# A change to a kernel

A Trainium2 kernel in raw Bass. Each change is traced through the code before it is run; then its result is given, and at the end why.

## The inputs

From the reference program:

~~~python
kernel_name = 'mk_decoder_preln_d4_seqx_r8_040d6f'
~~~

The reference program's inputs, by name, type and shape:

~~~text
x: float32 [8, 128, 128]
ctx_1024: float32 [8, 128, 128]
mask_BxS2_bf1: bool [8, 128]
L0_attn_ln_w: float32 [128]
L0_attn_ln_b: float32 [128]
L0_attn_W_in: float32 [128, 512]
L0_attn_conv_w: float32 [256, 1, 4]
L0_attn_conv_b: float32 [256]
L0_attn_W_xproj: float32 [256, 136]
L0_attn_W_dt: float32 [8, 256]
L0_attn_b_dt: float32 [256]
L0_attn_A_log: float32 [256, 64]
L0_attn_D: float32 [256]
L0_attn_W_out: float32 [256, 128]
L0_xattn_W_q: float32 [128, 128]
L0_xattn_W_kv: float32 [128, 256]
L0_xattn_W_c: float32 [128, 128]
L0_ffn_gate_weight: float32 [8, 128]
L0_ffn_w_gate: float32 [8, 64, 128]
L0_ffn_w_up: float32 [8, 64, 128]
L0_ffn_w_down: float32 [8, 128, 64]
L0_ffn_ws_gate: float32 [128, 128]
L0_ffn_ws_up: float32 [128, 128]
L0_ffn_ws_down: float32 [128, 128]
L1_attn_qkv_w: float32 [384, 128]
L1_attn_qkv_b: float32 [384]
L1_attn_proj_w: float32 [128, 128]
L1_attn_proj_b: float32 [128]
L1_attn_rel_pos_emb: float32 [255, 128]
L1_xattn_W: float32 [128, 256]
L1_xattn_b: float32 [128]
L1_ffn_Wg: float32 [128, 16]
L1_ffn_bg: float32 [16]
L1_ffn_bias: float32 [16]
L1_ffn_W1: float32 [16, 128, 256]
L1_ffn_b1: float32 [16, 256]
L1_ffn_W2: float32 [16, 256, 128]
L1_ffn_b2: float32 [16, 128]
L2_attn_wq: float32 [128, 128]
L2_attn_wk: float32 [128, 32]
L2_attn_wv: float32 [128, 32]
L2_attn_wo: float32 [128, 128]
L2_xattn_w_sim: float32 [384]
L2_xattn_b_sim: float32 [1]
L2_xattn_W_qv: float32 [512, 128]
L2_xattn_b_qv: float32 [128]
L2_ffn_ln1_w: float32 [128]
L2_ffn_ln1_b: float32 [128]
L2_ffn_ln2_w: float32 [128]
L2_ffn_ln2_b: float32 [128]
L2_ffn_Wqkv: float32 [128, 384]
L2_ffn_bqkv: float32 [384]
L2_ffn_Wo: float32 [128, 128]
L2_ffn_bo: float32 [128]
L2_ffn_gate_W: float32 [128, 8]
L2_ffn_fc1_w: float32 [8, 512, 128]
L2_ffn_fc1_b: float32 [8, 512]
L2_ffn_fc2_w: float32 [8, 128, 512]
L2_ffn_fc2_b: float32 [8, 128]
L3_attn_W_attn: float32 [128, 256]
L3_attn_b_attn: float32 [256]
L3_attn_W_k2: float32 [128, 128]
L3_attn_b_k2: float32 [128]
L3_attn_W_proj: float32 [128, 128]
L3_attn_b_proj: float32 [128]
L3_xattn_Wq: float32 [128, 128]
L3_xattn_bq: float32 [128]
L3_xattn_Wk: float32 [128, 128]
L3_xattn_bk: float32 [128]
L3_xattn_Wv: float32 [128, 128]
L3_xattn_bv: float32 [128]
L3_xattn_Wo: float32 [128, 128]
L3_xattn_bo: float32 [128]
L3_ffn_shared_up: float32 [512, 128]
L3_ffn_shared_gate: float32 [512, 128]
L3_ffn_shared_down: float32 [128, 512]
L3_ffn_routed_up: float32 [7, 512, 128]
L3_ffn_routed_gate: float32 [7, 512, 128]
L3_ffn_routed_down: float32 [7, 128, 512]
L3_ffn_router_w: float32 [7, 128]
~~~

## The kernel

This version passes the check below. Parts that the changes do not touch are left out, as marked.

~~~python
from contextlib import ExitStack
import numpy as np
import concourse.bass as bass
from concourse import mybir
F32 = mybir.dt.float32
BF16 = mybir.dt.bfloat16
U8 = mybir.dt.uint8
U32 = mybir.dt.uint32
I32 = mybir.dt.int32
ACT = mybir.ActivationFunctionType
ALU = mybir.AluOpType
AX = mybir.AxisListType
B, S, D = 8, 128, 128
T = B * S
HALF = 512
H, DH = 16, 8
HG = 4
NG = H // HG
EPS = 1e-5
NEG = -1.0e30
BIG = float(2 ** 30)
INNER, STATE, RANK, TAPS = 256, 64, 8, 4
# ... lines 23 to 29 stand in the diff
    def inc(self, instruction):
        instruction.then_inc(self.sem, 1)
# ... lines 32 to 36 left out
    def done(self, engine, instruction):
        engine.wait_ge(self.sem, self.inc(instruction))
# ... lines 39 to 44 left out
class Tally:
    def __init__(self, sem):
        self.sem, self.n, self.base = sem, 0, 0
    def by(self, n):
        self.n += n
        return n
    def at(self, n):
        return self.base + n
class Ring:
    def __init__(self, sem, depth, spare=0):
        self.sem, self.depth, self.spare = sem, depth, spare
# ... lines 56 to 61 left out
    table, at = {}, 0
    for name, n in name_shapes:
        table[name] = (at, n)
        at += n
    return table, at
# ... lines 67 to 73 stand in the diff
         ("L1a_q", D), ("L1a_k", D), ("L1a_v", D), ("L1a_o", D), ("L1a_bq", 1), ("L1a_bk", 1),
         ("L1x_w1", D), ("L1x_w2", D),
# ... lines 76 to 89 left out
SMALL_AT, SMALL_N = layout(SMALL)
ROWS_AT, ROWS_N = layout(ROWS)
class Model:
    def __init__(self, nc, ctx, dram):
        self.nc, self.dram = nc, dram
        self.n_norm = self.n_attn = self.n_tail = self.n_moe = self.n_route = 0
        def sb(name, shape, dt=F32):
            return ctx.enter_context(nc.sbuf_tensor(name, shape, dt))
        def sem(name):
            return ctx.enter_context(nc.semaphore(name))
        self.X = sb("X", [S, B, D])
# ... lines 101 to 105 left out
        self.mamba_pack = sb("mamba_pack", [128, MAMBA_N])
        self.small_pack = sb("small_pack", [128, SMALL_N])
# ... lines 108 to 110 left out
        self.causalb, self.strictb = sb("causalb", [S, S], BF16), sb("strictb", [S, S], BF16)
        self.flipb = sb("flipb", [S, S], BF16)
# ... lines 113 to 120 stand in the diff
        self.masked_cos, self.masked_sin = sb("masked_cos", [D, B, S]), sb("masked_sin", [D, B, S])
        self.q_mask, self.k_mask = sb("q_mask", [128, T], BF16), sb("k_mask", [128, T], BF16)
# ... lines 123 to 126 left out
        self.stored = sem("stored")
# ... lines 128 to 138 left out
        self.w_loaded = [sem(f"w_loaded{e}") for e in range(2)]
        self.up_done = Ring(sem("up_done"), 2)
# ... lines 141 to 149 left out
        self.sb, self.sem = sb, sem
# ... lines 151 to 158 left out
    def w(self, name, rows=slice(0, 128)):
        for table, pack in ((MAMBA_AT, self.mamba_pack), (SMALL_AT, self.small_pack)):
            if name in table:
                at, n = table[name]
                return pack[rows, at:at + n]
        raise KeyError(name)
    def row(self, name):
        at, n = ROWS_AT[name]
        return self.row_pack[:, at:at + n]
def bcast_mid(ap, n):
    return ap.unsqueeze(1).to_broadcast([ap.shape[0], n, ap.shape[1]])
def bcast_last(ap, n):
    return ap.unsqueeze(2).to_broadcast([ap.shape[0], ap.shape[1], n])
def start_stage(nc, m):
    d = m.dram
    with nc.Block() as block:
        @block.sync
        def _(sp):
            sp.dma_start(m.X[:], d["x"]).then_inc(m.loaded_x, 16)
            sp.dma_start(m.mamba_pack[:], d["mamba"]).then_inc(m.loaded_mamba, 16)
# ... lines 179 to 209 left out
class Norm:
    def __init__(self, nc, m, ctx, src, dst, weight=None, bias=None):
# ... lines 212 to 218 left out
        self.ps = ctx.enter_context(nc.psum_tensor(f"norm_ps{n}", [D, T], F32))
    def emit(self, block, complete=None):
        nc, m, n, src, dst, ps = self.nc, self.m, self.n, self.src, self.dst, self.ps
        stats, mv, ve, rstd, weight, bias = self.stats, self.mv, self.ve, self.rstd, self.weight, self.bias
        HB = B // 2
# ... lines 224 to 272 left out
def project(nc, m, jobs):
    with ExitStack() as ctx:
        ps = [ctx.enter_context(nc.psum_tensor(f"proj_ps{m.n_proj}_{i}", [128, HALF], F32)) for i in range(4)]
# ... lines 276 to 282 left out
        def _(pe):
            for u, (j, half) in enumerate(units):
                weights, sources = jobs[j][1:3]
# ... lines 286 to 292 left out
        def _(act):
            for u, (j, half) in enumerate(units):
                out, weights, sources, bias, func = (*jobs[j], None)[:5]
# ... lines 296 to 305 left out
def attention_inputs(nc, m, parts, v_source=None, v_weight=None, v_bias=None, turn=None, fresh=False):
    call = m.n_proj
    slots = 2 if turn else 4
    units = [(j, half) for j in range(len(parts)) for half in range(2)]
    with ExitStack() as ctx:
        ps = [[ctx.enter_context(nc.psum_tensor(f"in_ps{call}_{i}_{k}", [128, HALF], F32))
# ... lines 312 to 385 left out
def attend(nc, m, QT, KT, O, bias, beside=None):
# ... lines 387 to 389 left out
    UNITS = B * NG
    with ExitStack() as ctx:
        sb = lambda name, shape, dt=F32: ctx.enter_context(nc.sbuf_tensor(f"{name}_a{call}", shape, dt))
        ps = lambda name, shape: ctx.enter_context(nc.psum_tensor(f"{name}{call}", shape, F32))
# ... lines 394 to 400 left out
        PO, back = ps("PO", [128, NG, S]), ps("back", [S, NG, 128])
# ... lines 402 to 413 left out
        def _(pe):
# ... lines 415 to 419 left out
            def score(u):
                g, b = u % NG, u // NG
                rows = slice(32 * g, 32 * g + 32)
# ... lines 423 to 433 left out
            def weigh(u):
                g, b = u % NG, u // NG
                pe.wait_ge(m.pt_copied, U0 + u + 1)
                if g == 0 and b >= 1:
                    pe.wait_ge(m.po_copied, B0 + b)
                for j in range(HG):
                    t = nc.tensor.matmul(PO[32 * j:32 * j + 32, g, :], m.V[:, b, g * HG + j, :], PTs[u % 4][:, j, :],
                                         start=True, stop=True)
                t.then_inc(m.weighed, 1)
# ... lines 443 to 504 left out
        def _(act):
# ... lines 506 to 513 left out
            def evacuate(b):
# ... lines 515 to 517 left out
                nc.scalar.activation(POs[b % 2][:], PO[:], ACT.Copy).then_inc(m.po_copied, 1)
# ... lines 519 to 525 left out
def out_project(nc, m, O, weight, bias_row=None, bias_times=1.0, target=None, norm=None):
    Y = m.X if target is None else target
    n = m.n_tail
    m.n_tail += 1
    with ExitStack() as ctx:
        OT = ctx.enter_context(nc.sbuf_tensor(f"OT{n}", [D, T], F32))
        ps = ctx.enter_context(nc.psum_tensor(f"tail_t{n}", [D, T], F32))
        py = ctx.enter_context(nc.psum_tensor(f"tail_y{n}", [S, B, D], F32))
# ... lines 534 to 538 left out
        halves = [slice(0, HALF), slice(HALF, T)]
# ... lines 540 to 552 left out
        def _(act):
            for half in range(2):
                act.wait_ge(m.proj, base_p + half + 1)
                nc.scalar.activation(OT[:, halves[half]], ps[:, halves[half]], ACT.Copy).then_inc(m.evac, 1)
# ... lines 557 to 567 left out
class EarlyWork:
# ... lines 569 to 572 left out
        self.mask = m.O[:].rearrange("p b d -> p (b d)")
    def emit(self, block):
# ... lines 575 to 592 stand in the diff
            nc.vector.tensor_reduce(table[:], m.rel[:].rearrange("p c (h d) -> p c h d", h=H), AX.X,
                                    ALU.add).then_inc(summed, 1)
# ... lines 595 to 602 left out
        def _(act):
            act.wait_ge(m.loaded_rest, 80)
            nc.scalar.activation(mask, m.mask8[:], ACT.Copy).then_inc(widened, 1)
            act.wait_ge(widened, 1)
            nc.scalar.activation(m.q_mask[0:1, :], mask[0:1, :], ACT.Copy)
            nc.scalar.activation(m.k_mask[0:1, :], mask[0:1, :], ACT.Copy, scale=-BIG)
            act.wait_ge(turned, 1)
# ... lines 610 to 616 stand in the diff
            pool.wait_ge(widened, 1)
            pool.wait_ge(m.loaded_small, 16)
            view = mask.rearrange("p (b s) -> p b s", b=B)
            for out, name in ((m.masked_cos, "rope0c"), (m.masked_sin, "rope0s")):
                nc.gpsimd.tensor_tensor(out[:], view, bcast_mid(m.w(name), B), ALU.mult)
            for out, name in ((m.causalb, "causal"), (m.strictb, "strict"), (m.flipb, "flip")):
                nc.gpsimd.tensor_copy(out[:], m.w(name))
            nc.gpsimd.tensor_scalar(m.not_earlierb[:], m.w("causal"), 0.0, -1.0, ALU.is_gt, ALU.add)
def add_products(nc, m, terms, bias_row=None):
    with ExitStack() as ctx:
        py = ctx.enter_context(nc.psum_tensor(f"sum_y{m.n_proj}", [S, B, D], F32))
# ... lines 628 to 652 left out
        sb = lambda name, shape, dt=F32: outer.enter_context(nc.sbuf_tensor(name, shape, dt))
# ... lines 654 to 663 left out
def mamba_inputs(nc, m, u, gate, delta, du, A, A_pairs, D_order, B2, C2, Cz, du_stored):
    with ExitStack() as ctx:
        sb = lambda name, shape, dt=F32: ctx.enter_context(nc.sbuf_tensor(name, shape, dt))
        ps = lambda name, rows=128: ctx.enter_context(nc.psum_tensor(name, [rows, HALF], F32))
# ... lines 668 to 685 left out
        HB = B // 2
        halves = range(2)
        block = ctx.enter_context(nc.Block())
        @block.sync
        def _(sp):
            for h in halves:
                sp.wait_ge(du_ready, h + 1)
                for c in range(IC):
                    rows = m.dram["du_rows"][h * HB:(h + 1) * HB, c, :, :].rearrange("b r t -> r b t")
# ... lines 695 to 815 left out
def mamba_output(nc, m, gate, y):
    W_out = m.w("W_out").rearrange("p (c n) -> p c n", c=IC)
    with ExitStack() as ctx:
        py = ctx.enter_context(nc.psum_tensor("mamba_y", [S, B, D], F32))
        norm = Norm(nc, m, ctx, m.X, m.XN)
        early = EarlyWork(nc, m, ctx, norm.ps)
        gated = m.sem("mamba_gated")
# ... lines 823 to 848 left out
def scan_block(nc, m, u, delta, du, A_pairs, D_order, B2, C2, Cz, du_stored):
    UNITS, PER, DEEP = B * IC, 8, 3
    TILES = UNITS * PER
    with ExitStack() as ctx:
        sb = lambda name, shape, dt=F32: ctx.enter_context(nc.sbuf_tensor(name, shape, dt))
# ... lines 854 to 862 left out
        Y = ctx.enter_context(nc.psum_tensor("Y", [128, 4, 2, PAIRS], F32))
        YT = ctx.enter_context(nc.psum_tensor("YT", [128, 4, S], F32))
        spread_loaded = [m.sem(f"spread_loaded{k}") for k in range(R)]
        multiplied, decayed, fed, scanned, c_placed, summed, sum_copied, sum_turned, y_copied, zeroed = (
# ... lines 867 to 871 left out
        def _(sp):
            rows = m.dram["du_rows"]
# ... lines 874 to 894 left out
        def _(pe):
# ... lines 896 to 925 left out
            def turn_back(n):
# ... lines 927 to 930 left out
                for j in range(2):
                    rows = slice(64 * j, 64 * j + 64)
# ... lines 933 to 947 left out
        def _(act):
            def place_c(b):
                if b:
                    act.wait_ge(summed, IC * b)
                for j in range(2):
                    rows = slice(64 * j, 64 * j + 64)
# ... lines 954 to 961 left out
            def copy_y(n):
                b, c = n // IC, n % IC
                if n == 0:
                    for stored in du_stored:
                        act.wait_ge(stored, 16 * IC)
                act.wait_ge(sum_turned, n + 1)
                nc.scalar.activation(du[:, c, b * S:(b + 1) * S], YT[:, n % 2, :], ACT.Copy).then_inc(y_copied, 1)
# ... lines 969 to 994 left out
class Route:
    def __init__(self, nc, m, ctx, E, weight, kind, comb, rows=(), onehot=None, ps=None):
        self.nc, self.m, self.E, self.weight, self.kind, self.comb, self.rows = nc, m, E, weight, kind, comb, rows
# ... lines 998 to 1001 left out
        sb = lambda name, shape, dt=F32: ctx.enter_context(nc.sbuf_tensor(f"{name}_r{n}", shape, dt))
        self.val, self.eq = sb("val", [S, B, EP]), sb("eq", [S, B, EP])
        self.best, self.index = sb("best", [S, B, 8]), sb("index", [S, B, 8], U32)
        self.indexf, self.wt, self.tmp = sb("indexf", [S, B, 2]), sb("wt", [S, B, 2]), sb("tmp", [S, B])
        self.ps = ps if ps is not None else ctx.enter_context(nc.psum_tensor(f"logits{n}", [S, B, EP], F32))
    def emit(self, block):
        nc, m, n, E, EP, kind, comb = self.nc, self.m, self.n, self.E, self.EP, self.kind, self.comb
        val, eq, best, index, indexf = self.val, self.eq, self.best, self.index, self.indexf
        wt, tmp, ps = self.wt, self.tmp, self.ps
# ... lines 1011 to 1062 left out
                steps.done(dve, nc.vector.tensor_tensor(out, bcast_mid(m.w("iota16")[:, 0:EP], B),
                                                        bcast_last(indexf[:, :, k], EP), ALU.is_equal))
# ... lines 1065 to 1088 left out
def sparse_stage(nc, m, layer, routed, FC, kind, func, weights, source, rows=(), b2=None, gated=False, last=False,
                 residual=None, affine=None):
    E, EP = routed, 16 if routed > 8 else 8
    NB = E + (2 * T - E) // 128
    GROUPS = [range(q, min(q + 4, NB)) for q in range(0, NB, 4)]
    call = m.n_moe
    m.n_moe += 1
# ... lines 1096 to 1106 stand in the diff
        sem = lambda name: m.tally(name)
        onehot = sb("onehot", [S, EP, 16], BF16)
        seen, place, count = sb("seen", [S, N]), sb("place", [S, EP, 16]), sb("count", [S, EP, 16])
# ... lines 1110 to 1120 stand in the diff
        if gated:
            U = [bank(f"U{i}") for i in range(2)]
            silu = [sb(f"silu{i}", [128, HALF]) for i in range(2)]
            shared = sb("shared", [128, WIDTH])
            shared_hid = [m.pos_bias[:].rearrange("p (c x) s -> p c (x s)", c=FC), sb("shared_hid", [128, FC, HALF])[:]]
# ... lines 1126 to 1130 left out
        begun = sem("begun")
        norm = None if last else Norm(nc, m, ctx, m.X, m.XN)
# ... lines 1133 to 1144 stand in the diff
        rank = turned_ps[0]
        four = lambda t: t[:].rearrange("p (j d) -> p j d", j=4)
        halves = [slice(0, B // 2), slice(B // 2, B)]
        cols = lambda half: slice(half * HALF, (half + 1) * HALF)
        block = ctx.enter_context(nc.Block())
        if residual is not None:
            residual_added = sem("residual_added")
            @block.gpsimd
            def _(pool):
                nc.gpsimd.tensor_tensor(m.X[:], m.X[:], residual[:], ALU.add).then_inc(residual_added.sem, residual_added.by(1))
        route.emit(block)
# ... lines 1156 to 1207 stand in the diff
                pe.wait_ge(slots_loaded[q].sem, slots_loaded[q].at(16))
# ... lines 1209 to 1215 stand in the diff
                u = BESIDE + j
                pe.wait_ge(w_loaded[j % DEEP].sem, w_loaded[j % DEEP].at(16 * (j // DEEP + 1)))
# ... lines 1218 to 1224 stand in the diff
                for fc in range(FC if gated else 0):
                    at = slice(fc * 128, (fc + 1) * 128)
                    t = nc.tensor.matmul(U[u % UPS][:, at], W[j % DEEP][:, F + fc * 128:F + (fc + 1) * 128], x,
                                         start=True, stop=True)
                t.then_inc(up_done.sem, up_done.by(1))
# ... lines 1230 to 1237 stand in the diff
                                         start=(fc == 0), stop=(fc == FC - 1))
                t.then_inc(downed.sem, downed.by(1))
            def shared_up(u):
                half, fc = u // FC, u % FC
                if u >= UPS:
                    pe.wait_ge(hid_ready.sem, hid_ready.at(u - UPS + 1))
                for ps, at in ((G, fc * 128), (U, F + fc * 128)):
                    t = nc.tensor.matmul(ps[u % UPS][:], shared[:, at:at + 128], m.XNT[:, cols(half)], start=True,
                                         stop=True)
                t.then_inc(up_done.sem, up_done.by(1))
            def shared_to_down(half):
# ... lines 1249 to 1254 left out
                t.then_inc(shared_down.sem, shared_down.by(1))
# ... lines 1256 to 1259 left out
            pe.wait_ge(steps.sem, route.onehot_value)
            chosen = onehot[:].rearrange("p e g -> p (e g)")
            nc.tensor.matmul(rank[:, 0:N], m.onesb[:], chosen, start=True, stop=True)
            nc.tensor.matmul(rank[:, N:2 * N], m.not_earlierb[:], chosen, start=True, stop=True).then_inc(ranked.sem, ranked.by(1))
# ... lines 1264 to 1271 left out
            else:
                pe.wait_ge(comb_ready.sem, comb_ready.at(1))
                for b in range(B):
                    t = nc.tensor.transpose(norm.ps[0:EP, b * S:(b + 1) * S], comb[:, b, :], m.w("ident"))
                    if b % 4 == 3:
                        t.then_inc(comb_turned.sem, comb_turned.by(1))
                for b in range(B):
# ... lines 1279 to 1282 left out
                    if b % 4 == 3:
                        t.then_inc(b2_done.sem, b2_done.by(1))
                pe.wait_ge(begun.sem, begun.at(2))
            turn(0)
            for j in range(NB):
# ... lines 1288 to 1298 stand in the diff
                    act.wait_ge(up_done.sem, up_done.at(u + 1))
                    if u >= 2:
                        act.wait_ge(hid_ready.sem, hid_ready.at(u - 1))
                    nc.scalar.activation(silu[u % 2][:], G[u % UPS][:], func).then_inc(acted.sem, acted.by(1))
            else:
                for half in range(2):
                    act.wait_ge(comb_turned.sem, comb_turned.at(half + 1))
                    nc.scalar.activation(combT[:, cols(half)], norm.ps[0:EP, cols(half)], ACT.Copy
                                         ).then_inc(comb_copied.sem, comb_copied.by(1))
                for j in range(NB):
                    act.wait_ge(up_done.sem, up_done.at(j + 1))
                    if j >= HIDS:
                        act.wait_ge(downed.sem, downed.at(j - HIDS + 1))
                    for fc in range(FC):
                        t = nc.scalar.activation(hid[j % HIDS][:, fc, :], G[j % UPS][:, fc * 128:(fc + 1) * 128], func,
                                                 bias=W[j % DEEP][:, down + F + fc:down + F + fc + 1])
                    t.then_inc(acted.sem, acted.by(1))
# ... lines 1316 to 1321 stand in the diff
            steps.done(dve, nc.vector.scalar_tensor_tensor(
                out=count[:], in0=bcast_mid(iota, EP), scalar=128.0, in1=bcast_last(seen3[:, :, 15], 16), op0=ALU.mult,
                op1=ALU.is_lt))
            steps.done(dve, nc.vector.tensor_reduce(blocks[:], count[:], AX.X, ALU.add))
            steps.done(dve, nc.vector.tensor_tensor_scan(ends[:], m.run_on[:, 256:256 + EP], blocks[:], 0.0, ALU.mult,
# ... lines 1327 to 1334 left out
            nc.vector.tensor_copy(slot_i[:], slot[:]).then_inc(placed.sem, placed.by(1))
            steps.done(dve, nc.vector.tensor_tensor(past[:], bcast_last(m.w("iota128")[0:1, 0:NB], EP),
                                                    bcast_mid(ends[0:1, :], NB), ALU.is_ge))
            steps.done(dve, nc.vector.tensor_reduce(expert[:], past[:], AX.X, ALU.add))
            nc.vector.tensor_scalar(expert_i[:], expert[:], float(E - 1), None, ALU.min).then_inc(listed.sem, listed.by(1))
            def gate(u, out):
                dve.wait_ge(acted.sem, acted.at(u + 1))
                nc.vector.tensor_tensor(out, silu[u % 2][:], U[u % UPS][:], ALU.mult).then_inc(hid_ready.sem, hid_ready.by(1))
# ... lines 1343 to 1358 stand in the diff
                source = Y if gated else G
                nc.vector.tensor_tensor(x, x, four(source[half]), ALU.add).then_inc(begun.sem, begun.by(1))
            if gated:
# ... lines 1362 to 1366 left out
            else:
# ... lines 1368 to 1371 left out
                nc.vector.tensor_tensor(comb[:], comb[:], part[:], ALU.add).then_inc(comb_ready.sem, comb_ready.by(1))
# ... lines 1373 to 1377 left out
            for j in range(NB):
                if gated:
                    if j >= HIDS:
                        dve.wait_ge(downed.sem, downed.at(j - HIDS + 1))
# ... lines 1382 to 1399 stand in the diff
                for half in range(2):
# ... lines 1401 to 1403 left out
def ffn0_stage(nc, m):
    C, EC = 5, 4
# ... lines 1406 to 1408 left out
    with ExitStack() as ctx:
        sb = lambda name, shape, dt=F32: ctx.enter_context(nc.sbuf_tensor(f"{name}_f0", shape, dt))
        comb, combT = sb("comb", [S, B, 8]), sb("combT", [128, T])
        hid, up = sb("hid", [128, C, T]), sb("up", [128, C, T])
        wg, wu, wd = (m.w(f"L0f_{k}") for k in "gud")
        at = lambda c: slice(c * 128, (c + 1) * 128)
        hid_ready, spread_done, spread_used = (m.sem(n) for n in ("f0_hidden", "f0_spread", "f0_spread_used"))
        with ExitStack() as inner:
            psum = lambda name: [inner.enter_context(nc.psum_tensor(f"{name}_f0_{i}", [128, HALF], F32))
                                 for i in range(2)]
            G, U, P = psum("G"), psum("U"), psum("P")
            route = Route(nc, m, inner, 8, m.w("L0f_router"), "sigmoid", comb[:])
# ... lines 1421 to 1428 left out
            def _(pe):
                for u, (c, half) in enumerate(units):
# ... lines 1431 to 1435 left out
                    if u == 5:
                        pe.wait_ge(m.dve_steps.sem, route.comb_value)
# ... lines 1438 to 1449 left out
            def _(act):
                for u, (c, half) in enumerate(units):
                    act.wait_ge(m.proj, base_p + u + 1)
                    nc.scalar.activation(hid[:, c, cols(half)], G[u % 2][:], ACT.Silu)
                    nc.scalar.activation(up[:, c, cols(half)], U[u % 2][:], ACT.Copy).then_inc(m.evac, 1)
# ... lines 1455 to 1475 left out
def cross_attention0(nc, m):
    m.V = m.sb("V", [S, B, H, 32])
    m.pos_parts = [m.sb(f"pos_part{k}", [S, H, S], BF16) for k in range(3)]
    with ExitStack() as ctx:
        sb = lambda name, shape, dt=F32: ctx.enter_context(nc.sbuf_tensor(f"{name}_x0", shape, dt))
        QT, KT = sb("QT", [D, T]), sb("KT", [D, T])
        four = lambda a: (lambda half: a[:, half * (B // 2):(half + 1) * (B // 2), :])
# ... lines 1483 to 1490 left out
                m.pool_steps.done(pool, nc.gpsimd.tensor_tensor(m.pos_bias[:], bcast_mid(m.w("causal_flip"), H),
                                                                m.pos_bias[:], ALU.subtract))
# ... lines 1493 to 1502 left out
        sb = lambda name, shape, dt=F32: ctx.enter_context(nc.sbuf_tensor(f"{name}_a1", shape, dt))
# ... lines 1504 to 1513 left out
def ffn1_stage(nc, m):
    sparse_stage(nc, m, "L1f", 16, 2, "softmax_two", ACT.Relu, m.dram["L1f_w"], m.XN,
                 rows=(m.row("L1f_bg"), m.row("L1f_bias")), b2=m.w("L1f_b2", slice(0, 16)))
def attention2(nc, m):
    with ExitStack() as ctx:
        sb = lambda name, shape, dt=F32: ctx.enter_context(nc.sbuf_tensor(f"{name}_a2", shape, dt))
# ... lines 1520 to 1525 left out
def bidirectional2(nc, m):
    with ExitStack() as outer:
        sb = lambda name, shape, dt=F32: outer.enter_context(nc.sbuf_tensor(f"{name}_x2", shape, dt))
# ... lines 1529 to 1533 left out
        steps = m.dve_steps
        halves = [slice(0, HALF), slice(HALF, T)]
# ... lines 1536 to 1634 left out
        sb = lambda name, shape, dt=F32: ctx.enter_context(nc.sbuf_tensor(f"{name}_b2", shape, dt))
# ... lines 1636 to 1645 left out
        sb = lambda name, shape, dt=F32: ctx.enter_context(nc.sbuf_tensor(f"{name}_a3", shape, dt))
# ... lines 1647 to 1672 left out
                nc.vector.scalar_tensor_tensor(out=m.O[:], in0=O2[:], scalar=m.w("row1"), in1=m.O[:], op0=ALU.mult,
                                               op1=ALU.add)
    out_project(nc, m, m.O, m.w("L3a_o"), m.row("L3a_bo"), bias_times=2.0)
def autocorrelation3(nc, m):
    steps = m.dve_steps
    TOP = 4
    with ExitStack() as outer:
        sb = lambda name, shape, dt=F32: outer.enter_context(nc.sbuf_tensor(f"{name}_x3", shape, dt))
# ... lines 1681 to 1684 left out
        indexf, wt, one = sb("indexf", [128, TOP]), sb("wt", [128, TOP]), sb("one", [128, 1])
# ... lines 1686 to 1717 left out
                    steps.done(dve, nc.vector.tensor_scalar(out[:], m.w("iota128"), indexf[:, k:k + 1], wt[:, k:k + 1],
                                                            ALU.is_equal, ALU.mult))
# ... lines 1720 to 1746 left out
def autocorrelation_inputs(nc, m, transforms):
    with ExitStack() as ctx:
# ... lines 1749 to 1760 left out
        def _(pe):
            def linear(k):
                source = m.XNT if k == 0 else m.CT
# ... lines 1764 to 1795 left out
def build(nc, dram, stages):
    with ExitStack() as ctx:
# ... lines 1798 to 1802 left out
        with nc.Block() as block:
            @block.sync
            def _(sp):
                if stages < 3:
                    sp.wait_ge(m.bias_loaded, 16)
                if stages < N_STAGES:
                    for half in range(2):
                        bs = slice(half * (B // 2), (half + 1) * (B // 2))
                        sp.dma_start(dram["out"][:, bs, :], m.X[:, bs, :]).then_inc(m.stored, 16)
                sp.wait_ge(m.stored, 32)
# ... lines 1813 to 1815 left out
def pack(table, total, arrays, rows=128):
    out = np.zeros((rows, total), np.float32)
    for name, (at, n) in table.items():
# ... lines 1819 to 1821 left out
def host_arrays(i):
# ... lines 1823 to 1828 left out
    row, at = 32 * g + 8 * q + 4 * j + r, 64 * j + 32 * (g // 2) + 8 * q + 4 * (g % 2) + r
# ... lines 1830 to 1848 left out
    a["head_mask"] = np.where(p[:, None] // DH % HG == np.arange(HG), -(float(DH) ** -0.5), 0.0).astype(np.float32)
    a["causal"] = np.where(t[None, :] > t[:, None], -NEG, 0.0).astype(np.float32)
    a["flip"], a["causal_flip"] = a["ident"][::-1], a["causal"][::-1]
    a["strict"] = np.where(t[None, :] >= t[:, None], -NEG, 0.0).astype(np.float32)
# ... lines 1853 to 1858 stand in the diff
    a["rope0c"] = np.cos(ang0).T[d // 2]
    a["rope0s"] = np.sin(ang0).T[d // 2] * np.where(d % 2, 1, -1)[:, None]
    w2 = (1.0 / 10000.0 ** (np.arange(DH // 2, dtype=np.float32) / (DH // 2))).astype(np.float32)
    ang2 = np.arange(S, dtype=np.float32)[:, None] * w2
# ... lines 1863 to 1871 left out
    both = np.where((f == 0) | (f == S // 2), 1.0, 2.0)[:, None] / S
# ... lines 1873 to 1879 left out
    halves = p // DH * DH + (d + DH // 2) % DH
# ... lines 1881 to 1916 left out
def big_arrays(i):
# ... lines 1918 to 1922 left out
    out = {
# ... lines 1924 to 1926 left out
        "L2f_w": np.concatenate([i["L2_ffn_fc1_w"].transpose(0, 2, 1),
                                 by_chunks(i["L2_ffn_fc2_w"].transpose(0, 2, 1)),
                                 by_chunks(i["L2_ffn_fc1_b"][:, :, None])], axis=2),
    }
# ... lines 1931 to 1936 stand in the diff
    from concourse.bass_utils import run_bass_kernel_spmd
    i = {k: np.asarray(v) for k, v in inputs.items()}
# ... lines 1939 to 1949 left out
    dram = {name: nc.dram_tensor(name, list(v.shape), mybir.dt.from_np(v.dtype), kind="ExternalInput").ap()
# ... lines 1951 to 1958 stand in the diff
    return np.ascontiguousarray(np.asarray(result.results[0]["out"]).transpose(1, 0, 2))
~~~

## The check

Each version is built for the chip and then run in the instruction-level simulator with its race detector on. The run must end, and the outputs must be finite and agree with the reference within bounds. A version can fail by a data race, a semaphore race, a deadlock, NaN or inf, wrong values, a read of memory that it has not written, or a refusal by the build. The simulator fills memory that was never written with NaN and refuses most reads of bytes that still belong to an earlier tile.

## Change 1, to the kernel above

~~~diff
--- before.py
+++ after.py
@@ -23,7 +23,8 @@
 IC = INNER // 128
 FREQ = S // 2 + 1
 PAIRS, QUADS = 64, 16
-MOST_BLOCKS = 31
+ROW = D + 2
+BLOCKS = {"L1f": 31, "L2f": 23, "L3f": 22}
 class Steps:
     def __init__(self, sem):
         self.sem, self.n, self.i, self.k = sem, 0, None, 0
@@ -67,7 +68,7 @@
 MAMBA = [("ident", 128), ("ln_w", 1), ("ln_b", 1), ("W_in", 2 * INNER), ("conv_w", IC * TAPS), ("conv_b", IC),
          ("W_xproj", IC * (RANK + 4 * STATE)), ("W_dt", INNER), ("b_dt", IC), ("A_log", IC * STATE), ("Dskip", IC),
          ("W_out", IC * D), ("pair_rows", 2 * QUADS), ("order", 128), ("alternate", 128)]
-SMALL = [("head_mask", HG), ("causal", S), ("strict", S), ("flip", S), ("causal_flip", S), ("row1", 1), ("iota16", 16), ("iota128", 128),
+SMALL = [("head_mask", HG), ("causal", S), ("strict", S), ("flip", S), ("causal_flip", S), ("row1", 1), ("iota16", 16), ("iota128", 128), ("numbers", 16),
          ("rope0c", S), ("rope0s", S), ("rope2c", S), ("rope2s", S),
          ("L0x_q", D), ("L0x_qs", D), ("L0x_k", D), ("L0x_ks", D), ("L0x_v", D), ("L0x_o", D),
          ("L0f_router", 8), ("L0f_g", 640), ("L0f_u", 640), ("L0f_d", 640), ("L0f_sel", 512),
@@ -113,8 +114,8 @@
         self.causal = lambda g, b: [(self.identb[:], bcast_mid(self.causalb[:], HG))]
         self.strict = lambda g, b: [(self.identb[:], bcast_mid(self.strictb[:], HG))]
         self.onesb, self.not_earlierb = sb("onesb", [S, S], BF16), sb("not_earlierb", [S, S], BF16)
-        self.zeros, self.run_on = sb("zeros", [128, D]), sb("run_on", [128, 17 * 16])
-        self.slots_zeroed = sem("slots_zeroed")
+        self.run_on = sb("run_on", [128, 17 * 16])
+        self.slots_set = sem("slots_set")
         self.rel = sb("rel", [128, 2, D])
         self.pos_bias = sb("pos_bias", [S, H, S])
         self.mask8 = sb("mask8", [128, T], U8)
@@ -575,18 +576,18 @@
         nc, m, table, tableT, mask, ps = self.nc, self.m, self.table, self.tableT, self.mask, self.ps
         summed, turned, copied, stored = (m.sem(n) for n in ("table_summed", "table_turned", "table_copied",
                                                              "table_stored"))
-        widened, zeros_ready = m.sem("mask_widened"), m.sem("zeros_ready")
+        widened = m.sem("mask_widened")
         tab = m.dram["rel_table"]
         @block.sync
         def _(sp):
-            sp.wait_ge(zeros_ready, 1)
-            sp.dma_start(m.dram["slots_x"].rearrange("(j p) d -> p j d", p=128), bcast_mid(m.zeros[:], MOST_BLOCKS)
-                         ).then_inc(m.slots_zeroed, 16)
             sp.wait_ge(copied, 1)
             sp.dma_start(tab, tableT[:]).then_inc(stored, 16)
             sp.wait_ge(stored, 16)
             sp.dma_start(m.pos_bias[:], bass.AP(tab.tensor, tab.offset, [[1, S], [2 * S, H], [1, S]])
                          ).then_inc(m.bias_loaded, 16)
+            for layer in ("L1f", "L2f", "L3f"):
+                slots = m.dram[f"slots_{layer}"]
+                sp.dma_start(slots, m.dram["slots"][0:slots.shape[0], :]).then_inc(m.slots_set, 16)
         @block.vector
         def _(dve):
             dve.wait_ge(m.loaded_rest, 80)
@@ -610,7 +611,6 @@
             nc.scalar.activation(tableT[:], ps, ACT.Copy).then_inc(copied, 1)
         @block.gpsimd
         def _(pool):
-            nc.gpsimd.memset(m.zeros[:], 0.0).then_inc(zeros_ready, 1)
             nc.gpsimd.memset(m.onesb[:], 1.0)
             m.pool_steps.done(pool, nc.gpsimd.memset(m.run_on[:], 1.0))
             nc.gpsimd.memset(m.run_on[:, 0:16 * 16].rearrange("p (e g) -> p e g", g=16)[:, :, 0], 0.0)
@@ -1096,11 +1096,13 @@
     F = FC * 128
     down = 2 * F if gated else F
     WIDTH = down + F + (0 if gated else FC)
-    DEEP, UPS, HIDS = 3, (2 if gated else 3), 3
+    UPS, HIDS, LAG = (2, 3, 1) if gated else (3, 4, 2)
     TURNS = 2 if gated else 1
+    XTS = 3
     BESIDE = 2 * FC if gated else 0
     N = EP * 16
-    slots_x, slots_y = (m.dram[name][0:NB * 128, :] for name in ("slots_x", "slots_y"))
+    slots = m.dram[f"slots_{layer}"]
+    results = m.dram["results"][0:2 * T + NB * 128, :]
     with ExitStack() as ctx:
         sb = lambda name, shape, dt=F32: ctx.enter_context(nc.sbuf_tensor(f"{name}_s{call}", shape, dt))
         bank = lambda name: ctx.enter_context(nc.psum_tensor(f"{name}_s{call}", [128, HALF], F32))
@@ -1110,11 +1112,14 @@
         blocks, ends, first = sb("blocks", [S, EP]), sb("ends", [S, EP]), sb("first", [S, EP])
         slot, slot_i = sb("slot", [S, 16]), sb("slot_i", [S, 16], I32)
         past, expert, expert_i = sb("past", [1, NB, EP]), sb("expert", [1, NB]), sb("expert_i", [1, NB], I32)
-        W = [sb(f"W{i}", [128, WIDTH]) for i in range(DEEP)]
+        dead = [m.mamba_pack[:, 128:], m.small_pack[:, SMALL_AT["L0x_q"][0]:SMALL_AT[f"{layer}_router"][0]]]
+        W = [space[:, i * WIDTH:(i + 1) * WIDTH] for space in dead for i in range(space.shape[1] // WIDTH)]
+        W += [sb(f"W{i}", [128, WIDTH])[:] for i in range(2)]
+        DEEP = len(W)
         hid = [sb(f"hid{i}", [128, FC, 128]) for i in range(HIDS)]
-        xs, XT = sb("xs", [128, NB, D]), sb("XT", [D, NB * 128])
-        ys = xs
-        back = sb("back", [S, 16, D])
+        rows_out = sb("rows_out", [S, 2, B, ROW])
+        xs, XT = sb("xs", [128, NB, ROW]), [sb(f"XT{i}", [D, HALF]) for i in range(XTS)]
+        back = sb("back", [S, 2, B, D])
         G = [bank(f"G{i}") for i in range(UPS)]
         turned_ps = [bank(f"turned{i}") for i in range(TURNS)]
         Y = [bank(f"Y{i}") for i in range(2)]
@@ -1133,12 +1138,13 @@
         route = Route(nc, m, ctx, E, m.w(f"{layer}_router"), kind, None, rows, onehot,
                       Y[0][:, 0:B * EP].rearrange("p (b e) -> p b e", b=B))
         ranked, placed, listed, scattered = (sem(n) for n in ("ranked", "placed", "listed", "scattered"))
+        numbered, copied_out, weight_set = sem("numbered"), sem("copied_out"), sem("weight_set")
         slots_loaded = [sem(f"slots_loaded{q}_") for q in range(len(GROUPS))]
         w_loaded = [sem(f"w_loaded{i}_") for i in range(DEEP)]
         turned, turned_copied, up_done, acted, hid_ready = (
             sem(n) for n in ("turned", "turned_copied", "up_done", "acted", "hid_ready"))
-        downed, y_copied, y_stored = (sem(n) for n in ("downed", "y_copied", "y_stored"))
-        gathered = [sem(f"gathered{b}_") for b in range(B)]
+        downed, y_weighed, returned = (sem(n) for n in ("downed", "y_weighed", "returned"))
+        brought = [sem(f"brought{half}_") for half in range(2)]
         combined = sem("combined")
         hidden = hid_ready if gated else acted
         steps = m.dve_steps
@@ -1156,52 +1162,50 @@
         @block.sync
         def _(sp):
             def fetch(j):
+                e = sp.value_load(expert_i[0:1, j:j + 1], min_val=0, max_val=E - 1)
                 if j >= DEEP:
                     sp.wait_ge(downed.sem, downed.at(j - DEEP + 1))
-                e = sp.value_load(expert_i[0:1, j:j + 1], min_val=0, max_val=E - 1)
-                sp.dma_start(W[j % DEEP][:], weights[bass.ds(e, 1)].squeeze(0)).then_inc(w_loaded[j % DEEP].sem, w_loaded[j % DEEP].by(16))
-            def store(q):
-                js = GROUPS[q]
-                sp.wait_ge(y_copied.sem, y_copied.at(q + 1))
-                out = slots_y[js[0] * 128:(js[-1] + 1) * 128, :].rearrange("(j p) d -> p j d", p=128)
-                sp.dma_start(out, ys[:, js[0]:js[-1] + 1, :]).then_inc(y_stored.sem, y_stored.by(16))
+                sp.dma_start(W[j % DEEP], weights[bass.ds(e, 1)].squeeze(0)).then_inc(w_loaded[j % DEEP].sem, w_loaded[j % DEEP].by(16))
             if gated:
                 sp.dma_start(shared[:], weights[E]).then_inc(shared_loaded.sem, shared_loaded.by(16))
             sp.wait_ge(listed.sem, listed.at(1))
-            for j in range(DEEP):
+            for j in range(min(DEEP, NB)):
                 fetch(j)
             sp.wait_ge(scattered.sem, scattered.at(16 * 16))
             for q, js in enumerate(GROUPS):
-                rows = slots_x[js[0] * 128:(js[-1] + 1) * 128, :].rearrange("(j p) d -> p j d", p=128)
+                rows = slots[js[0] * 128:(js[-1] + 1) * 128, :].rearrange("(j p) d -> p j d", p=128)
                 sp.dma_start(xs[:, js[0]:js[-1] + 1, :], rows).then_inc(slots_loaded[q].sem, slots_loaded[q].by(16))
-            stored = 0
             for j in range(DEEP, NB):
                 fetch(j)
-                if j % 4 == 3 and j >= 7:
-                    store(stored)
-                    stored += 1
-            for q in range(stored, len(GROUPS)):
-                store(q)
+            sp.wait_ge(returned.sem, returned.at(16 * NB))
+            for half in range(2):
+                for k in range(2):
+                    rows = m.dram["results"][k * T + half * HALF:k * T + (half + 1) * HALF, :]
+                    sp.dma_start(back[:, k, halves[half], :], rows.rearrange("(b t) d -> t b d", t=S)
+                                 ).then_inc(brought[half].sem, brought[half].by(16))
             if last:
                 for half in range(2):
-                    sp.wait_ge(combined.sem, combined.at(4 * half + 4))
+                    sp.wait_ge(combined.sem, combined.at(half + 1))
                     sp.dma_start(m.dram["out"][:, halves[half], :], m.X[:, halves[half], :]).then_inc(m.stored, 16)
         @block.gpsimd
         def _(pool):
-            pool.wait_ge(m.slots_zeroed, 16)
+            nc.gpsimd.tensor_copy(rows_out[:, :, :, D].bitcast(I32), m.w("numbers").rearrange("p (k b) -> p k b", k=2)
+                                  ).then_inc(numbered.sem, numbered.by(1))
+            pool.wait_ge(m.slots_set, 48)
+            pool.wait_ge(numbered.sem, numbered.at(1))
+            pool.wait_ge(copied_out.sem, copied_out.at(2))
+            pool.wait_ge(weight_set.sem, weight_set.at(1))
             pool.wait_ge(placed.sem, placed.at(1))
             for b in range(B):
                 for k in range(2):
                     g = k * B + b
-                    nc.gpsimd.indirect_dma_start(slots_x, bass.IndirectOffsetOnAxis(ap=slot_i[:, g:g + 1], axis=0),
-                                                 source[:, b, :], None).then_inc(scattered.sem, scattered.by(16))
-            pool.wait_ge(y_stored.sem, y_stored.at(16 * len(GROUPS)))
-            for b in range(B):
-                for k in range(2):
-                    g = k * B + b
-                    nc.gpsimd.indirect_dma_start(back[:, g, :], None, slots_y,
-                                                 bass.IndirectOffsetOnAxis(ap=slot_i[:, g:g + 1], axis=0)
-                                                 ).then_inc(gathered[b].sem, gathered[b].by(16))
+                    nc.gpsimd.indirect_dma_start(slots, bass.IndirectOffsetOnAxis(ap=slot_i[:, g:g + 1], axis=0),
+                                                 rows_out[:, k, b, :], None).then_inc(scattered.sem, scattered.by(16))
+            for j in range(NB):
+                pool.wait_ge(y_weighed.sem, y_weighed.at(j + 1))
+                number = xs[:, j, D:D + 1].bitcast(I32)
+                nc.gpsimd.indirect_dma_start(results, bass.IndirectOffsetOnAxis(ap=number, axis=0), xs[:, j, 0:D], None
+                                             ).then_inc(returned.sem, returned.by(16))
         @block.tensor
         def _(pe):
             def turn(q):
@@ -1209,7 +1213,7 @@
                 if q >= TURNS:
                     pe.wait_ge(turned_copied.sem, turned_copied.at(q - TURNS + 1))
                 for j in GROUPS[q]:
-                    t = nc.tensor.transpose(turned_ps[q % TURNS][:, j % 4 * 128:(j % 4 + 1) * 128], xs[:, j, :],
+                    t = nc.tensor.transpose(turned_ps[q % TURNS][:, j % 4 * 128:(j % 4 + 1) * 128], xs[:, j, 0:D],
                                             m.w("ident"))
                 t.then_inc(turned.sem, turned.by(1))
             def up(j):
@@ -1218,7 +1222,7 @@
                 pe.wait_ge(turned_copied.sem, turned_copied.at(j // 4 + 1))
                 if u >= UPS:
                     pe.wait_ge(hidden.sem, hidden.at(u - UPS + 1))
-                x = XT[:, j * 128:(j + 1) * 128]
+                x = XT[j // 4 % XTS][:, j % 4 * 128:(j % 4 + 1) * 128]
                 for fc in range(FC):
                     at = slice(fc * 128, (fc + 1) * 128)
                     t = nc.tensor.matmul(G[u % UPS][:, at], W[j % DEEP][:, at], x, start=True, stop=True)
@@ -1230,8 +1234,8 @@
             def to_down(j):
                 q = j // 4
                 pe.wait_ge(hidden.sem, hidden.at(BESIDE + j + 1))
-                if j % 4 == 0 and q >= 2:
-                    pe.wait_ge(y_copied.sem, y_copied.at(q - 1))
+                if j >= 8:
+                    pe.wait_ge(y_weighed.sem, y_weighed.at(j - 7))
                 for fc in range(FC):
                     t = nc.tensor.matmul(four(Y[q % 2])[:, j % 4, :], hid[j % HIDS][:, fc, :],
                                          W[j % DEEP][:, down + fc * 128:down + (fc + 1) * 128],
@@ -1288,11 +1292,14 @@
                 up(j)
                 if j % 4 == 1 and j // 4 + 1 < len(GROUPS):
                     turn(j // 4 + 1)
-                if j >= 1:
-                    to_down(j - 1)
-            to_down(NB - 1)
+                if j >= LAG:
+                    to_down(j - LAG)
+            for j in range(NB - LAG, NB):
+                to_down(j)
         @block.scalar
         def _(act):
+            for k in range(2):
+                nc.scalar.activation(rows_out[:, k, :, 0:D], source[:], ACT.Copy).then_inc(copied_out.sem, copied_out.by(1))
             m.load_table(act, func)
             if gated:
                 for u in range(BESIDE + NB):
@@ -1316,6 +1323,8 @@
         @block.vector
         def _(dve):
             iota = m.w("iota16")
+            nc.vector.tensor_copy(rows_out[:, :, :, D + 1], route.wt[:].rearrange("p b k -> p k b")
+                                  ).then_inc(weight_set.sem, weight_set.by(1))
             seen3 = seen[:].rearrange("p (e g) -> p e g", g=16)
             dve.wait_ge(ranked.sem, ranked.at(1))
             steps.done(dve, nc.vector.tensor_tensor_scan(seen[:], m.run_on[:, 0:N], rank[:, 0:N], 0.0, ALU.mult, ALU.add))
@@ -1343,16 +1352,18 @@
             def copy_turned(q):
                 n = len(GROUPS[q]) * 128
                 dve.wait_ge(turned.sem, turned.at(q + 1))
-                out, in_ = XT[:, q * HALF:q * HALF + n], turned_ps[q % TURNS][:, 0:n]
+                if q >= XTS:
+                    dve.wait_ge(up_done.sem, up_done.at(BESIDE + 4 * (q - XTS + 1)))
+                out, in_ = XT[q % XTS][:, 0:n], turned_ps[q % TURNS][:, 0:n]
                 if affine is None:
                     t = nc.vector.tensor_copy(out, in_)
                 else:
                     t = nc.vector.tensor_scalar(out, in_, affine[0], affine[1], ALU.mult, ALU.add)
                 t.then_inc(turned_copied.sem, turned_copied.by(1))
-            def copy_y(q):
-                js = GROUPS[q]
-                dve.wait_ge(downed.sem, downed.at(js[-1] + 1))
-                nc.vector.tensor_copy(ys[:, js[0]:js[-1] + 1, :], four(Y[q % 2])[:, 0:len(js), :]).then_inc(y_copied.sem, y_copied.by(1))
+            def weigh(j):
+                dve.wait_ge(downed.sem, downed.at(j + 1))
+                nc.vector.tensor_scalar(xs[:, j, 0:D], four(Y[j // 4 % 2])[:, j % 4, :], xs[:, j, D + 1:D + 2], None,
+                                        ALU.mult).then_inc(y_weighed.sem, y_weighed.by(1))
             def begin(half, done):
                 dve.wait_ge(done.sem, done.at(half + 1))
                 x = m.X[:, halves[half], :]
@@ -1382,18 +1393,16 @@
                     gate(BESIDE + j, hid[j % HIDS][:].rearrange("p c s -> p (c s)"))
                 if j % 4 == 1 and j // 4 + 1 < len(GROUPS):
                     copy_turned(j // 4 + 1)
-                if j >= 1 and j % 4 == 0:
-                    copy_y(j // 4 - 1)
-            copy_y(len(GROUPS) - 1)
+                if j >= LAG + 1:
+                    weigh(j - LAG - 1)
+            for j in range(NB - LAG - 1, NB):
+                weigh(j)
         def combine(dve, half):
-            for b in range(half * (B // 2), (half + 1) * (B // 2)):
-                x = m.X[:, b, :]
-                dve.wait_ge(gathered[b].sem, gathered[b].at(32))
-                weigh = lambda k: nc.vector.scalar_tensor_tensor(
-                    out=x, in0=back[:, k * B + b, :], scalar=route.wt[:, b, k:k + 1], in1=x, op0=ALU.mult, op1=ALU.add)
-                steps.done(dve, weigh(0))
-                weigh(1).then_inc(combined.sem, combined.by(1))
-            return combined.sem, combined.at(4 * half + 4)
+            dve.wait_ge(brought[half].sem, brought[half].at(32))
+            x = m.X[:, halves[half], :]
+            steps.done(dve, nc.vector.tensor_tensor(x, x, back[:, 0, halves[half], :], ALU.add))
+            nc.vector.tensor_tensor(x, x, back[:, 1, halves[half], :], ALU.add).then_inc(combined.sem, combined.by(1))
+            return combined.sem, combined.at(half + 1)
         if last:
             @block.vector
             def _(dve):
@@ -1853,6 +1862,7 @@
     a["row1"] = (t[:, None] > 0).astype(np.float32)
     a["iota16"] = np.tile(np.arange(16, dtype=np.float32), (128, 1))
     a["iota128"] = np.tile(np.arange(128, dtype=np.float32), (128, 1))
+    a["numbers"] = (np.arange(16) * 128 + p[:, None]).astype(np.float32)
     w0 = (1.0 / 10000.0 ** (np.arange(1, DH + 1, 2, dtype=np.float32) / DH)).astype(np.float32)
     ang0 = np.arange(1, S + 1, dtype=np.float32)[:, None] * w0
     d = p % DH
@@ -1931,6 +1941,8 @@
     gate, up, down = (np.concatenate([i[f"L3_ffn_routed_{n}"], i[f"L3_ffn_shared_{n}"][None]]).transpose(0, 2, 1)
                       for n in ("gate", "up", "down"))
     out["L3f_w"] = np.concatenate([gate, up, by_chunks(down)], axis=2)
+    out["slots"] = np.zeros((max(BLOCKS.values()) * 128, ROW), np.float32)
+    out["slots"].view(np.int32)[:, D] = 2 * T + np.arange(len(out["slots"]))
     return {k: np.ascontiguousarray(v) for k, v in out.items()}
 def kernel(**inputs):
     import concourse.bacc as bacc
@@ -1951,8 +1963,9 @@
             for name, v in arrays.items()}
     dram["rel_table"] = nc.dram_tensor("rel_table", [H, 2 * S], F32, kind="Internal").ap()
     dram["du_rows"] = nc.dram_tensor("du_rows", [B, IC, 128, S], F32, kind="Internal").ap()
-    for name in ("slots_x", "slots_y"):
-        dram[name] = nc.dram_tensor(name, [MOST_BLOCKS * 128, D], F32, kind="Internal").ap()
+    for layer, blocks in BLOCKS.items():
+        dram[f"slots_{layer}"] = nc.dram_tensor(f"slots_{layer}", [blocks * 128, ROW], F32, kind="Internal").ap()
+    dram["results"] = nc.dram_tensor("results", [2 * T + max(BLOCKS.values()) * 128, D], F32, kind="Internal").ap()
     dram["out"] = nc.dram_tensor("out", [S, B, D], F32, kind="ExternalOutput").ap()
     build(nc, dram, N_STAGES)
     result = run_bass_kernel_spmd(nc, [arrays], core_ids=[0])
~~~

### Trace

1. Hunks in order.
- Constants: `ROW` = 130 and `BLOCKS` (31, 23, 22) replace `MOST_BLOCKS`.
- `SMALL` gains `numbers` (16 columns).
- `zeros` and `slots_zeroed` go; `slots_set` is new.
- EarlyWork: the zeroing DMA and its wait on `zeros_ready` go; three DRAM-to-DRAM copies into `slots_{layer}`, each +16 on `slots_set`.
- Pool memset of `zeros` removed.
- `UPS, HIDS, LAG` = (2,3,1) gated, (3,4,2) otherwise; `XTS` = 3; `slots`, `results`.
- `W` becomes views into `mamba_pack` and `small_pack` plus two tiles; `rows_out`, `xs` of width 130, an `XT` ring, `back` [S,2,B,D].
- New tallies `numbered`, `copied_out`, `weight_set`, `y_weighed`, `returned`, `brought`.
- SP: `value_load` ahead of the wait, stores removed, `results` loaded into `back`. Pool: numbers copy, scatter to `slots`, scatter to `results`.
- PE `turn` reads 0:D; `up` reads the `XT` ring; `to_down` waits on `y_weighed`; lag `LAG`.
- ACT copies `source` into `rows_out`.
- DVE copies `route.wt` into column D+1; `copy_turned` gains a wait; `weigh(j)` replaces `copy_y`; `combine` adds `back`.
- Host: `numbers`, `slots`, DRAM tensors.

2. Block counts. NB = E + (2048 − E)//128: E=16 gives 16+15 = 31, E=8 gives 23, E=7 gives 22. The L1f call shows E=16, matching 31. The L2f and L3f calls are left out. `results` has 2048 + 3968 rows; default numbers `2 * T + np.arange` reach 2048 + NB·128 − 1, inside the slice.

3. `rows_out` writers. Column D: Pool, `numbered`. Columns 0:128: ACT, two increments, waited at 2. Column 129: DVE, `weight_set`. All are waited for before the scatter, and all 130 columns are written. `numbers[p, g]` = g·128 + p with g = k·8 + b, so the row is k·T + b·128 + p; the load reads `k * T + half * HALF` as `(b t) d -> t b d`, which agrees. Indices are unique: real rows once each, empty slots their own default. The lines that produce `source`, and whether it is ready at block start, are left out. The `route.wt` copy follows `route.emit` on DVE; whether its last write ends in `steps.done` is left out too.

4. Reuse of packs as `W`. For L1f, F = 256, WIDTH = 256+256+2 = 514. The mamba pack holds 128+2+512+8+2+528+256+2+128+2+256+32+256 = 2112 columns; past `ident` 1984, so 3 slots. Could a dead region still be read? `ident` (0:128) is kept. `iota16`, `iota128`, `numbers` and the rope tables lie before `L0x_q`. `L1f_b2` survives if listed after `L1f_router`; that part of `SMALL` is left out, so DEEP cannot be formed. Fetch j ≥ DEEP waits `downed.at(j - DEEP + 1)`, which covers the matmuls on slot j % DEEP; the bias read by ACT precedes `to_down` through `acted`. Closed for any DEEP ≥ 5.

5. `XT` ring. `copy_turned(3)` overwrites `XT[0]` after `up_done.at(BESIDE + 4)`, meaning up(0..3) are complete; q=7 waits for 20, up(16..19), the readers of `XT[1]` from q=4. PE issues turn(3) at j=9, after up(9), so the wait is met and closes no cycle.

6. Progress, ungated, LAG=2. PE `to_down(8)` comes at loop j=10 and needs `y_weighed` ≥ 1. DVE does weigh(0) at its j=3, needing `downed` 1, issued at PE j=2. `hid` ring: ACT at j=4 waits `downed.at(1)`; fine with HIDS=4. G ring: up(3) waits `acted` 1. Gated, LAG=1: gate(j) at j=3 waits `downed.at(1)`, PE issues to_down(0) at j=1. The tail weighs NB−LAG−1..NB−1, so `y_weighed` reaches NB and `returned` 16·NB. No deadlock found.

7. Semaphores with several DMAs. `slots_set` waits for the total 48, `scattered` 256, `returned` 16·NB, `brought[half]` 32. Each is a full total. `w_loaded[i]` has one DMA in flight because the next waits on `downed`. No semaphore race here.

8. `xs[:, j, 0:D]` overwritten by weigh(j): PE read it in turn(j//4), which precedes up(j) through `turned_copied`, then `downed`. The read of `xs[:, j, D+1]` follows `slots_loaded` by the same chain. The scatter of block j waits `y_weighed.at(j + 1)`. Ordered.

9. PSUM bank of `Y`. Each `Y[i]` is `[128, HALF]` fp32, 2 KiB per partition, one bank, and `four` cuts it into four column groups of 128. The old code read a whole group in `copy_y(q)` after `downed.at(js[-1] + 1)`, when PE had finished all four blocks of that bank, and PE returned only after `y_copied.at(q - 1)`. That pairing went with the removed block.
Now weigh(j) reads `four(Y[j // 4 % 2])[:, j % 4, :]` after `downed.at(j + 1)` only. Is PE kept out of that bank meanwhile?
- weigh(0) reads Y[0] columns 0:128, all 128 partitions, once `downed` = 1.
- to_down(1) writes Y[0] columns 128:256. Its waits: `hidden.at(BESIDE + 2)`, and `y_weighed` only `if j >= 8`.
- Ungated: `hidden` is `acted`, from ACT, which waits on `up_done` and `downed`, never on `y_weighed`. DVE's earlier waits before weigh(0) are `turned` 2 from copy_turned(1), issued at PE j=1, before to_down(0). So weigh(0) is unordered against to_down(1), (2), (3).
- Middle: weigh(12) reads Y[1] slot 0; to_down(13) writes Y[1] slot 1 after `y_weighed.at(6)`, weigh(5). Unordered.
- Last: weigh(28) against to_down(29), (30) in Y[1], which wait for weigh(21), (22).
- Gated, LAG=1: weigh(0) is issued at DVE j=2, after gate(2) has released to_down(2), which writes Y[0] slot 2 concurrently.
The Trainium skill, page "PSUM — Partial Sum Buffer", states that two engines on one bank and quadrant at once collide even at disjoint columns, and that guarding must go by bank × quadrant rather than address. The wait `y_weighed.at(j - 7)` protects the same columns eight blocks back, not the bank. The conflict is unordered for three of every four blocks.

10. Operand legality. weigh has one PSUM tensor input and an SBUF pointer scalar at column 129, 4-byte aligned. The Pool copy converts fp32 to an I32 view in SBUF; values stay below 2048. The offset AP `xs[:, j, D:D + 1]` is one element per partition. Scatter rows are 520 and 512 contiguous bytes. How the builder treats these the Trainium skill does not say.

11. In the L1f stage space falls: `XT` from 15872 to 6144 bytes, one fewer own `W` tile, against 8320 for `rows_out`, 248 more for `xs` and one more `hid` tile of 1024.

12. `results` across layers: the next layer's scatter comes in a later block, after the `brought` waits. The `back` load reads only rows 0:2048, all written if each token and choice has a slot.

13. Weighing. Counts, rings and values hold. The one fault shown by printed lines is step 9: a DVE read and PE writes in the same bank of `Y` with no semaphore between them, first met in the L1f stage at weigh(0) against to_down(1). The forecast is a failure by data race, as a PSUM bank conflict.

Verdict before the run: it fails with a data race (chance of passing: 30 in 100).

### Result

The version failed with a data race.

~~~text
PsumBankConflict: PSUM bank conflict (core 0): DVE READ(Y0_s0) and the earlier PE WRITE(Y0_s0) both use PSUM bank 4, partitions 0-31, and nothing orders them: the earlier instruction is PE instruction #4272 and engine DVE is only synchronized with PE instructions through #4268.
Prior Instruction I-8993 :  PE Matmult out=[dt.float32@Y0_s0_set+128:[[512, 128], [1, 128]]] in=[dt.float32@mamba_pack_set+1026:[[2112, 128], [1, 128]], dt.float32@hid1_s0_set+128:[[256, 128], [1, 128]]] start_tensor_calc=False stop_tensor_calc=True tile_size=(128, 128) tile_position=(0, 0)  update:S[moe_downed]++1
Current Instruction I-9445 : DVE TensorScalarPtr wait:S[moe_downed]>=1 out=[dt.float32@xs_s0_set:[[4030, 128], [1, 128]]] in=[dt.float32@Y0_s0_set:[[512, 128], [1, 128]], dt.float32@xs_s0_set+129:[[4030, 128], [1, 1]]] op0=AluOpType.mult reverse0=False op1=AluOpType.bypass reverse1=False apply_transpose=False is_tensor_scalar_addr=False is_scalar_tensor_tensor=False is_tensor_tensor_scan=False negate_second_output=False  update:S[moe_y_weighed]++1
~~~

## Trying a fix

Step 9 found this: `weigh(0)` is the DVE read of `Y0_s0` after `moe_downed` >= 1, and the PE write at `Y0_s0` + 128 is `to_down(1)`, PE instruction #4272, beyond #4268. A repair must separate neighbouring blocks by bank and hold each bank until its last block is weighed.

~~~diff
--- before.py
+++ after.py
@@ -1233,10 +1233,9 @@
                 t.then_inc(up_done.sem, up_done.by(1))
             def to_down(j):
-                q = j // 4
                 pe.wait_ge(hidden.sem, hidden.at(BESIDE + j + 1))
-                if j >= 8:
-                    pe.wait_ge(y_weighed.sem, y_weighed.at(j - 7))
+                if j >= 2:
+                    pe.wait_ge(y_weighed.sem, y_weighed.at(j - 1))
                 for fc in range(FC):
-                    t = nc.tensor.matmul(four(Y[q % 2])[:, j % 4, :], hid[j % HIDS][:, fc, :],
+                    t = nc.tensor.matmul(Y[j % 2][:, 0:D], hid[j % HIDS][:, fc, :],
                                          W[j % DEEP][:, down + fc * 128:down + (fc + 1) * 128],
                                          start=(fc == 0), stop=(fc == FC - 1))
@@ -1363,5 +1362,5 @@
             def weigh(j):
                 dve.wait_ge(downed.sem, downed.at(j + 1))
-                nc.vector.tensor_scalar(xs[:, j, 0:D], four(Y[j // 4 % 2])[:, j % 4, :], xs[:, j, D + 1:D + 2], None,
+                nc.vector.tensor_scalar(xs[:, j, 0:D], Y[j % 2][:, 0:D], xs[:, j, D + 1:D + 2], None,
                                         ALU.mult).then_inc(y_weighed.sem, y_weighed.by(1))
             def begin(half, done):
~~~

`weigh(j)` and `to_down(j + 1)` now use different banks, and `to_down(j + 2)` waits for `weigh(j)`. At loop step j, PE needs `weigh(j - LAG - 2)`, which DVE issues one step earlier from work PE has already issued, so no cycle closes. No space is added. The remaining risk is the gated stage, where `Y[1]` is written sooner after `begin`, and faults in later stages that the first run never reached. Chance of passing: 72 in 100.

The patched version passed the check.

The run confirms the patch: it cures the fault by moving each neighbouring block to the other bank and reusing a bank only after its `weigh`. The printed lines leave no like pair on `Y` to mend. The words "A repair must separate neighbouring blocks by bank" were too strict: neighbours may share a bank if a wait orders each matmul after the DVE reads before it and each DVE read after the matmuls before it. `to_down(j)` now waits for `weigh(j - 2)` instead of `weigh(j - 8)`, and columns 128:512 of each `Y` bank go unused by the blocks. What orders the reads of `Y` in `begin` before `to_down` in the gated stage rests partly on left-out lines; for it there is only the passing run. The patched version was not run on a chip.

## Why change 1 failed

The rule comes from the Trainium skill, "PSUM — Partial Sum Buffer": two engines must be kept apart by bank × quadrant, even at disjoint columns. Before the change, `copy_y` read a bank after `downed.at(js[-1] + 1)`, and PE came back to it only after `y_copied.at(q - 1)`.

A chip would be harmed whenever the two accesses overlap: by that page a collision raises error 1004 and colliding reads mostly return wrong data (not run).

The trace in hindsight. Step 9 decided it and named the reported pair.

Step 9 undercounts at "three of every four blocks". In the ungated stage `weigh(3)` reads slot 3 of `Y[0]` and is also unordered against `to_down(8)`, which writes slot 0 of that bank: it waits for `weigh(0)`, and the last DVE work that PE has waited for by then is `copy_turned(2)`, which comes before `weigh(3)`.

Steps 2 (E of L2f, L3f), 3 (`source`, `route.wt`) and 4 (`L1f_b2`, DEEP) rested on left-out lines. The patch touches none of them and the patched version passed, so they raise no fault in the simulator. The failing version was built and simulated, so the builder accepted the operands of step 10.

To carry over. When a PSUM evacuation changes from once per bank to once per column slice, check which matmuls can write other slices of that bank, in the same quadrants, while each read runs. A wait that protects only the same columns leaves the bank unguarded.
